# A change to a kernel

A Trainium2 kernel in raw Bass for eight cores. Each change is traced through the code before it is run; then its result is given, and at the end why.

## The inputs

The reference program's inputs, by name, type and shape, before any split over the cores:

~~~text
L0_attn_x: float32 [4, 2048, 2048]
L0_attn_Wq: float32 [2048, 1024]
L0_attn_Wk: float32 [2048, 1024]
L0_attn_Wkg1: float32 [2048, 16]
L0_attn_Wkg2: float32 [16, 1024]
L0_attn_bkg2: float32 [1024]
L0_attn_Wv: float32 [2048, 2048]
L0_attn_Wg: float32 [2048, 2048]
L0_attn_bg: float32 [2048]
L0_attn_Wo: float32 [2048, 2048]
L0_ffn_w_gate: float32 [8192, 2048]
L0_ffn_w_up: float32 [8192, 2048]
L0_ffn_w_down: float32 [2048, 8192]
~~~

## The kernel

This version passes the check below. Parts that the changes do not touch are left out, as marked.

~~~python
import contextlib
import numpy as np
import concourse.bass as bass
import concourse.mybir as mybir
from concourse.bass_utils import run_bass_kernel_spmd
F32 = mybir.dt.float32
BF16 = mybir.dt.bfloat16
FP16 = mybir.dt.float16
FP8 = mybir.dt.float8e4
I8T = mybir.dt.int8
U16 = mybir.dt.uint16
AF = mybir.ActivationFunctionType
OP = mybir.AluOpType
AX = mybir.AxisListType
D = 2048
H = 8
DV = 256
CH = 128
TOK = 1024
NCH = TOK // CH
GA = 512
CPG = GA // CH
NG = TOK // GA
I8 = 8192
EPS = 1e-5
LN16 = float(np.log(16.0))
CW2 = float(1.0 / np.sqrt(2048.0))
CW8 = float(1.0 / np.sqrt(8192.0))
def hadamard(n):
    h = np.array([[1.0]], np.float32)
    while h.shape[0] < n:
        h = np.block([[h, h], [h, -h]])
    return np.ascontiguousarray(h, np.float32)
def tile_cols(w, m=128):
    di, no = w.shape
    t = w.reshape(di // 128, 128, no // m, m).transpose(2, 1, 0, 3)
# ... lines 37 to 43 stand in the diff
    def __init__(self, h, sem):
        self.h, self.sem, self.n, self.last, self.met = h, sem, {}, None, {}
    def __call__(self, instr, sem=None):
        sem = self.sem if sem is None else sem
        self.n[sem.name] = self.n.get(sem.name, 0) + 1
        self.last = (sem, self.n[sem.name])
        instr.then_inc(sem, 1)
        return self.last
    def wait(self):
        if self.last:
            self.h.wait_ge(*self.last)
    def need(self, tok):
        if tok and self.met.get(tok[0].name, 0) < tok[1]:
            self.met[tok[0].name] = tok[1]
            self.h.wait_ge(*tok)
def gate_up_order():
    alone, both = list(range(NS)), list(range(NS, 64))
    steps = [("g", oc, (0,)) for oc in alone] + [("g", oc, (0, 1)) for oc in both]
    for i, b in enumerate(both):
        steps.append(("u", b, (0, 1)))
        steps += [("u", a, (0,)) for a in alone if a * len(both) // NS == i]
    steps.append(("g", 0, (1,)))
    for oc in alone[1:]:
        steps += [("g", oc, (1,)), ("u", oc - 1, (1,))]
    return steps + [("u", NS - 1, (1,))]
STEPS_GU = gate_up_order()
NGU = len(STEPS_GU)
DN1, DNJ, LAST = NGU + 48, NGU + 96, NGU + 106
NSTEP = NGU + 112
def unit_table():
    table, k = [], 0
    for kind, oc, grps in STEPS_GU:
        table.append([(k + i, g) for i, g in enumerate(grps)])
        k += len(grps)
    return table, k
UNITS, NUNIT = unit_table()
LAST_UNIT = [max(k for us in UNITS for k, g in us if g == gg) for gg in range(2)]
FIRST_UP = min(s for s in range(NGU) if STEPS_GU[s][0] == "u")
FIRST_1 = min(s for s in range(NGU) if 1 in STEPS_GU[s][2])
# ... lines 83 to 89 stand in the diff
        self.job, self.of, self.stored, self.nstore, self.nload = None, None, False, 0, 0
class Early:
    def __init__(self, what):
        self.what, self.job, self.stored, self.nstore = what, None, True, 0
class Job:
    def __init__(self, n, what, entry, pos, eng, count, slot, prev):
        self.n, self.what, self.entry, self.pos = n, what, entry, pos
        self.eng, self.count, self.slot, self.prev, self.early = eng, count, slot, prev, None
        self.nth = prev.nth + 1 if prev else 1
        self.col = 64 * (what[0] == "u") + what[1]
def entry_table():
    ents, at_step, jobs, first = [], [], [], {}
    count, last, turn = {"a": 0, "v": 0, "t": 0}, {}, [0]
    sums = iter([(kind, i) for kind in "gud" for i in range(64)])
    sums_left = {"g": 64, "u": 64, "d": 64}
    JOB, COPY, EARLY = 3.0, 0.76, list(range(8)) + list(range(10, 48, 5))
    def add_job(what, entry, eng, slots):
        count[eng] += 1
        slot = slots[turn[0] % len(slots)]
        turn[0] += 1
        jobs.append(Job(len(jobs), what, entry, entry.i if entry else len(ents) - 1, eng, count[eng],
                        slot, last.get(slot)))
        last[slot] = jobs[-1]
    def add_sum(eng, slots):
        what = next(sums)
        sums_left[what[0]] -= 1
        add_job(what, None, eng, slots)
    def add_early(what, slots):
        first[what] = Early(what)
        add_job(what, None, "t", slots)
        jobs[-1].early, first[what].job = first[what], jobs[-1]
    def add(what, step, slots):
        e = Entry(len(ents), what, step)
        ents.append(e)
        if what in first:
            e.of = first[what]
            e.of.stored = True
        else:
            first[what] = e
            add_job(what, e, "t", slots)
            e.job = jobs[-1]
        return e
    for eng in SUMS_ATT:
# ... lines 133 to 139 stand in the diff
        at_step.append(add((kind, oc), s, slots))
        dma = max(dma, pe - 8.0) + (JOB + COPY * (oc < NS) if new else COPY)
        pe = max(pe, dma - 8.0) + 3.45 * len(grps) + (
            0.45 if LAST_1[0] + LEAD[0] <= s < LAST_1[0] + LEAD[0] + 32 else 0.0)
        dma += 0.4 * len(grps) * (kind == "u") + 0.76 * (LAST_1[0] + 2 <= s < LAST_1[0] + 34)
        n = 0
        while n < len(grps) and s >= NS + 2:
            if sums_left["u"] and (dma + JOB <= pe or sums_left["u"] > FIRST_UP - 6 - s):
                add_sum("a", slots)
                dma += JOB
            elif sums_left["d"] and not sums_left["u"] and dma + JOB <= pe:
# ... lines 151 to 157 stand in the diff
            else:
                break
            n += 1
    for s in range(112):
        at_step.append(add(("d", s % 48 if s < 96 else s - 48), NGU + s, (0, 1, 2, 7)))
    ns, nl, ne = [0] * RING, [0] * RING, [0] * 8
    for j in jobs:
        if j.early:
            ne[j.slot] += 1
            j.early.nstore = ne[j.slot]
    for e in ents:
        if e.stored:
            ns[e.slot] += 1
            e.nstore = ns[e.slot]
        if e.of is not None:
            nl[e.slot] += 1
            e.nload = nl[e.slot]
    return ents, at_step, jobs
ENTS, ENT_AT, JOBS = entry_table()
SUMS, FJOBS = JOBS[:len(SUMS_ATT)], JOBS[len(SUMS_ATT):]
def sums_done(kind, eng):
# ... lines 179 to 185 stand in the diff
def copies_after(step):
    return [e for e in ENTS if e.of is not None and ENTS[e.i - RING].step + 1 == step]
STEP_SUM = [None] + [1 + max(s for s in range(NGU) for j in jobs_of_step(s)
# ... lines 189 to 195 stand in the diff
        self.t_stats, self.t_xh, self.t_tr = prep or ([], [], [])
        self.had = [t_had + q for q in range(nq)]
        self.out = [nq + q if q < rot else q - rot for q in range(nq)]
        free = [x for x in range(nq + 4) if x not in self.out]
        free = sorted(free, key=lambda x: (x < nq, x)) if rot < nq else free
        spare, self.M, self.A = free[0], free[1], free[2:4]
        idx, self.pairs = list(self.out), []
        def rec(lo, m):
            nonlocal spare
            if m == 1:
                return
            rec(lo, m // 2)
            rec(lo + m // 2, m // 2)
            for i in range(m // 2):
                a, b = lo + i, lo + m // 2 + i
                sa, sb = idx[a], idx[b]
                self.pairs.append((sa, sb, spare, lo + m - 1, m == nq))
                idx[a], spare = spare, sa
        rec(0, nq)
        self.idx, self.spare = idx, spare
        self.finals = [x for p in self.pairs if p[4] for x in (p[2], p[1])]
        self.free = [spare, self.M] + self.A
# ... lines 218 to 239 left out
        self.t_col = t + (3 if n else 2)
        self.t_bc = t + (4 if n else 3)
        t = self.t_bc
# ... lines 243 to 253 left out
            vb, ab = vfree(t), afree(t)
        self.t_end = t
class Long:
    def __init__(self, n, last, base):
        nq = 16
        self.n, self.nq, self.idx = n, nq, list(range(nq))
        self.t_stats, self.t_xh, self.t_tr, self.pairs = [], [], [], []
        self.spare, self.M, self.A = nq, nq + 1, [nq + 2, nq + 3]
        self.free = [self.spare, self.M] + self.A
        self.b_bc, self.b_q = base
        self.t_load = last + 2
        self.had = [last + LEAD[n - 2] + q for q in range(2 * nq)]
        self.t_abs = [None] * nq
        self.t_max = [None] + [self.had[2 * j + 1] + 1 for j in range(1, nq)]
        self.t_fold = max(self.t_max[-1], STEP_SUM[2]) + 1
        self.t_col = self.t_fold + (3 if n == 2 else 2)
        self.t_bc = self.t_fold + (5 if n == 2 else 3)
        self.t_q = [self.t_bc + i for i in range(nq)]
        self.t_qc = list(self.t_q)
        t = self.t_qc[-1] + 1
        self.t_end = t
XF = [
# ... lines 276 to 283 stand in the diff
x0.t_abs, x0.t_max, x0.t_fold, x0.t_col, x0.t_bc = [None] * 4, [None, -10, -10, -10], -9, -5, -4
# ... lines 285 to 292 stand in the diff
        for g in grps if kind == "u" else ():
            first.setdefault(s + LAG, []).append((g, oc))
            done[g, oc // 4] = s + LAG + 1
    for (g, q), s in sorted(done.items(), key=lambda x: (x[1], x[0])):
        saves.setdefault(s, []).append((g, q))
    u = 48
    for s in range(NSTEP):
        for g, oc in first.get(s, ()):
            unit["first", g, oc] = u
            u += 1
        for x in XF[2:]:
            if s in x.had:
                unit["second", x.n - 2, s - x.had[0]] = u
# ... lines 306 to 314 stand in the diff
    return (u // 4, u % 4) if u < 8 else (2 + u % 2, (u - 8) // 2)
RU, B4, n_ru, n_b4 = {}, {}, 0, 0
for d in range(5):
    for c in range(NCH):
        us = [("v", d, c)] + ([("s", d, 0), ("s", d, 1)] if c == 1 else []) if d < 4 else []
        for u in us + ([("g", d - 1, c)] if d else []):
            RU[u] = n_ru
            n_ru += 1
        bs = [("k", d - 1, c // 2 + 1)] if d and c in (0, 2, 4) else []
        bs += [("k", d, 0)] if d < 4 and c == 6 else []
        for b in bs + ([("o", 2 * (d - 2) + (c - 4) // 2, c % 2)] if d >= 2 and c >= 4 else []):
            B4[b] = n_b4
            n_b4 += 1
for h, vh in ((6, 0), (6, 1), (7, 0), (7, 1)):
    B4[("o", h, vh)] = n_b4
    n_b4 += 1
def pj(g, j):
    return 15 - j if g else j
def build():
    nc = bass.Bass("TRN2", target_bir_lowering=False)
    din = lambda name, shape: nc.dram_tensor(name, shape, F32, kind="ExternalInput").ap()
    x_own = din("x_own", [TOK, D])
# ... lines 337 to 350 left out
    tern_gu = nc.dram_tensor("tern_gu", [2 * NS * 128, D], FP8, kind="Internal").ap()
    tern_d = nc.dram_tensor("tern_d", [64 * 128, D], FP8, kind="Internal").ap()
    hid_d = [nc.dram_tensor(f"hid{g}", [I8, GA], FP16, kind="Internal").ap() for g in range(NG)]
    x1_d = nc.dram_tensor("x1_d", [TOK, D], BF16, kind="Internal").ap()
    top = contextlib.ExitStack()
    RA = lambda name, shape, dt: top.enter_context(nc.sbuf_tensor(name, shape, dt))
    SEM = lambda name: top.enter_context(nc.semaphore(name))
# ... lines 358 to 365 left out
    rstdo = RA("rstdo", [128, 2 * NCH], F32)
# ... lines 367 to 382 left out
    KB = 1024
    O_X, O_R, O_P0, O_K, O_Q0, O_Q1 = 0, 32 * KB, 64 * KB, 96 * KB, 128 * KB, 144 * KB
    O_W, O_M = 160 * KB, 184 * KB
    assert BASE + O_M + 20 * KB <= nc.sbuf_usable_end
# ... lines 387 to 389 left out
    x_res = AT("x_res", [128, NCH, D], BF16, O_X)
# ... lines 391 to 401 left out
    xh_pre = AT("xh_pre", [128, NCH, D], BF16, O_K)
    kp = AT("kp", [128, NCH, 1024], BF16, O_Q0)
# ... lines 404 to 416 left out
    dl = AT("dl", [128, H * NCH], F32, O_M + 19 * KB + 512)
    bso = AT("bso", [128, 2 * NCH, 6], F32, O_M + 18 * KB)
    mvo = AT("mvo", [128, 2 * NCH, 2], F32, O_M + 18 * KB + 512)
    idb_t, mask_t = im_t[:, 0:128], im_t[:, 128:256]
    kq = AT("kq", [128, H, NCH, 2, CH], BF16, O_K)
    o_h = AT("o_h", [128, H, NCH, DV], FP16, O_K)
    wq_s = [AT(f"wq_s{i}", [128, 16, 128], BF16, O_Q0 + 4 * KB * i) for i in range(4)]
    gkln = AT("gkln", [128, 1024], FP16, O_Q1)
    gkc = AT("gkc", [128, NCH, CH], F32, O_Q1 + 2 * KB)
    e1 = [AT(f"e1_{i}", [128, 1024], BF16, O_Q1 + (6, 12)[i] * KB) for i in range(2)]
    e3 = [AT(f"e3_{i}", [128, 1024], BF16, O_Q1 + (8, 14)[i] * KB) for i in range(2)]
    rmask = AT("rmask", [128, NCH, CH], FP16, O_Q1 + 10 * KB)
# ... lines 429 to 432 left out
    v_p = AT("v_p", [128, NCH, 2 * DV], BF16, O_M)
# ... lines 434 to 438 left out
    a_t = [AT(f"a_t{c}", [128, D], FP16, O_M + 4 * KB * c) for c in range(CPG)]
# ... lines 440 to 448 left out
    XQ_DST = [[quad(xq[g], q) for q in range(4)] for g in range(2)] + [
        [SLOTS[2 + g][XF[2 + g].idx[q]].bitcast(BF16) for q in range(16)] for g in range(2)]
    y_t = [[SLOTS[2 + g][XF[2 + g].free[c]] for c in range(CPG)] for g in range(2)]
    late = [SLOTS[2][XF[2].idx[q]] for q in range(16)]
# ... lines 453 to 483 left out
    s_av, s_ar, s_x1 = SEM("attn_var"), SEM("attn_rstd"), SEM("x1_ready")
    s_wab, s_wav = SEM("weight_abs"), SEM("weight_abs_vector")
    s_sr, s_sm, s_sc2 = SEM("stat_red"), SEM("stat_mm"), SEM("stat_scale")
    s_x1s, s_x1l = SEM("x1_saved"), [SEM(f"x1_loaded{i}") for i in range(5)]
# ... lines 488 to 504 left out
    def used(step):
        if step < NGU:
            return s_gu, UNITS[step][-1][0] + 1
        d = step - NGU
        if d % 16 == 15:
            return s_dnb, (d // 16 + 1) * 4
        assert step < LAST
# ... lines 512 to 522 left out
    def wait_job(h, j):
        if j.early:
            h.wait_ge(s_es[j.slot], 16 * j.early.nstore)
        else:
            h.wait_ge({"a": s_wab, "v": s_wav, "t": s_ter}[j.eng], j.count)
# ... lines 528 to 534 left out
    def copy_of(what):
        kind, i = what
# ... lines 537 to 556 left out
    def tensor_program(t):
# ... lines 558 to 643 left out
        for q in range(32):
# ... lines 645 to 649 left out
            elif q == 1:
                t.wait_ge(s_kpe[1], 8)
            for c in range(NCH):
                mm = t.matmul(out=ps[q % 4][:, 0:512], lhsT=xh_pre[:, c, j * 128:(j + 1) * 128],
                              rhs=kp[:, c, half * 512:(half + 1) * 512], start=(c == 0),
                              stop=(c == NCH - 1))
# ... lines 656 to 693 left out
        def bank_free(r):
            if r >= 3:
                t.wait_ge(s_re, r - 2)
            elif r == 0:
# ... lines 698 to 746 left out
        def o_transposes(h, vh):
# ... lines 748 to 750 left out
            for c in range(NCH):
# ... lines 752 to 778 left out
        for d in range(5):
            e, f = d - 1, d - 2
            for c in range(NCH):
# ... lines 782 to 798 left out
        def wo_part(G, u, js):
            cb, ci = wo_order(G, u)
            for j in js:
                mm = t.matmul(out=ps[u % 4][:, 0:512],
                              lhsT=P_T[G][:, pj(G, j), ci * 128:(ci + 1) * 128],
                              rhs=wo_s[cb][:, j, :], start=(j == 0), stop=(j == 15))
            if js[-1] == 15:
                mm.then_inc(s_wm, 1)
        def wo_unit(G, u):
            if G == 0 and u in (4, 8, 9):
                t.wait_ge(s_wo[wo_order(G, u)[0]], 16)
            t.wait_ge(s_we, 16 * G + u - 3)
            wo_part(G, u, range(16))
# ... lines 812 to 815 left out
        for ci in range(CPG):
            wo_part(0, ci, range(12))
# ... lines 818 to 822 left out
        for ci in range(CPG):
            wo_part(0, ci, range(12, 16))
        def weight_sums(n):
            t.wait_ge(s_sr, n + 1)
            t.wait_ge(s_oe, 4 * NCH) if n == 0 else t.wait_ge(s_bcc, 4 if n == 1 or DOWN_FIRST else 5)
# ... lines 828 to 831 left out
        def prep_transposes(x, c):
            t.wait_ge(s_xh, x.n * CPG + c + 1)
            if x.n == 0 and c == 0:
                t.wait_ge(s_b4e, n_b4)
                t.wait_ge(s_tu, 7 * H)
                t.wait_ge(s_oe, 4 * NCH)
# ... lines 838 to 872 left out
        def max_transposes(x):
# ... lines 874 to 876 left out
            t.wait_ge(s_sc2, (1, 1, 3 if DOWN_FIRST else 2, 3)[x.n])
# ... lines 878 to 888 left out
        def beside(step):
            for g, oc in FIRST_AT.get(step, ()):
                first_pass(g, oc, [k for k, gg in UNITS[step - LAG] if gg == g][0])
            for x in XF:
# ... lines 893 to 897 left out
                elif step in x.had:
                    second_pass(x.n - 2, step - x.had[0])
                if step == x.t_col:
                    max_transposes(x)
                if step == x.t_bc:
                    broadcast(x, 0)
                if step == x.t_bc + 1 and x.n < 2:
# ... lines 905 to 910 left out
        def gate_up(step):
            e = ENT_AT[step]
            wait_tile(e)
            for k, g in UNITS[step]:
                t.wait_ge(s_gue, k - 3) if k >= 4 else t.wait_ge(s_we, 29 + k)
                for j in range(16):
                    if j % 4 == 0 and step in (0, FIRST_1):
# ... lines 918 to 921 left out
        def down_part(step, g, tok, bank):
            k4 = (step - NGU) % 16
            w = tq[ENT_AT[step].slot][:].rearrange("p j c -> p (j c)")
# ... lines 925 to 931 left out
        def down(step):
            b, k4 = (step - NGU) // 16, (step - NGU) % 16
            wait_tile(ENT_AT[step])
            if b in (0, 3):
                t.wait_ge(s_xq, 8 + 16 * (b // 3) + k4 + 1)
            for g in range(2) if b == 6 else (b // 3,):
                for tok in range(CPG):
                    if k4 == 0 and b == 0:
                        t.wait_ge(s_gue, NUNIT - 3 + tok)
                    elif k4 == 0 and b != 3:
                        t.wait_ge(s_dev, 4 * (0, 0, 1, 2, 2, 3, 4 + g)[b] + tok + 1)
                    mm = down_part(step, g, tok, tok + 4 * (b in (3, 5) or g and b == 6))
                    if k4 == 15:
                        mm.then_inc(s_dnb, 1)
            if k4 < 15:
                mm.then_inc(s_dn, 1)
        def down_last():
            for g in range(2):
                for tok in range(CPG):
                    for step in range(LAST, NSTEP):
                        if g == 0 and tok == 0:
                            wait_tile(ENT_AT[step])
                        mm = down_part(step, g, tok, 4 * g + tok)
                    mm.then_inc(s_dnb, 1)
        for step in range(WO0 + 4, 0):
            if step == WO0 + 6:
                weight_sums(0)
            beside(step)
            wo_unit(step >= WO1, step - (WO1 if step >= WO1 else WO0))
# ... lines 961 to 967 stand in the diff
    def vector_program(v):
        own = Own(v, own_v)
        for tile in (t1p[0], t1p[1], t1o):
            v.memset(tile[:], 1.0)
        for i, val in enumerate(CVALS):
            ms = v.memset(cst_t[:, i:i + 1], val)
        ms.then_inc(s_set, 1)
        def x_stats(n):
            v.wait_ge(s_xin[n % 2], 16 * (n // 2 + 1))
            if n >= 1:
                own.wait()
            for i in range(4):
                own(v.bn_stats(out=bst[:, 0, 6 * i:6 * i + 6],
                               in_=xin[n % 2][:, i * 512:(i + 1) * 512]))
            own.wait()
            if n >= 2:
                v.wait_ge(s_lx, n - 1)
            own(v.bn_aggr(out=mvx[:, n % 2, :], in_=bst[:, 0, :]), s_lv)
        def x_norm(n):
            v.wait_ge(s_lr, n + 1)
            if n >= 10:
                v.wait_ge(s_xtp, 2 * (n - 1))
# ... lines 990 to 1003 left out
        sums = iter([j for j in SUMS if j.eng == "v"])
# ... lines 1005 to 1060 left out
        for h in range(H):
# ... lines 1062 to 1073 left out
            v.tensor_tensor(out=kq[:, h, :, 0, :], in0=kq[:, h, :, 0, :],
                            in1=e3[h % 2][:].rearrange("p (c f) -> p c f", c=NCH),
# ... lines 1076 to 1133 left out
        def o_aggr(e):
# ... lines 1135 to 1137 left out
            for n in range(2 * NCH):
                own(v.bn_aggr(out=mvo[:, n, :], in_=bso[:, n, :]), s_ov if n == 2 * NCH - 1 else None)
        def o_norm(e, part):
            v.wait_ge(s_or, e + 1)
            for n in range(NCH * part, NCH * part + NCH):
# ... lines 1143 to 1145 left out
                own(i, s_on if n == 2 * NCH - 1 else None)
# ... lines 1147 to 1153 left out
        for d in range(5):
            e, f = d - 1, d - 2
            for c in range(NCH):
# ... lines 1157 to 1165 left out
                    block(e, c // 2 + 1)
                if d < 4 and c == 6:
                    block(d, 0)
                if f >= 0 and c >= 4:
                    gate_o(2 * f + (c - 4) // 2, c % 2)
                if d < 4 and c == 7:
                    state_bf(d, 0)
                if f >= 0 and c == 0:
                    o_stats(f, 7)
                    o_aggr(f)
                if e >= 0:
                    gates(e, c)
                    if c >= 1:
                        o_stats(e, c - 1)
                if f >= 0 and c in (1, 2):
                    o_norm(f, c - 1)
        o_stats(3, 7)
        o_aggr(3)
        o_norm(3, 0)
        o_norm(3, 1)
        for h in (6, 7):
            gate_o(h, 0)
            gate_o(h, 1)
# ... lines 1189 to 1201 stand in the diff
            v.wait_ge(s_xl[G], 16)
            own.need(tok)
            own(v.tensor_tensor(out=x_res[:, 4 * G + ci, :], in0=x_res[:, 4 * G + ci, :], in1=a[:],
                                op=OP.add), s_x1)
        def weight_sums(n):
            lo = 64 * (n == 1)
            v.wait_ge(s_wab, sums_done("gud"[n], "a"))
            v.wait_ge(s_wav, sums_done("gud"[n], "v"))
            if n:
                v.wait_ge(s_sm, n)
            own(v.tensor_reduce(out=sred[:, 0:1], in_=scol[:, lo:lo + 64], axis=AX.X, op=OP.add), s_sr)
        def weight_scales(n):
            col = slice(n, n + 1)
            v.wait_ge(s_sm, n + 1)
            own(v.tensor_scalar(out=s_col[:, col], in0=ps[7][:, 0:1], scalar1=1.0 / (D * I8),
                                scalar2=EPS, op0=OP.mult, op1=OP.max))
            own.wait()
            own(v.tensor_scalar(out=s127[:, col], in0=s_col[:, col], scalar1=1.0 / 127.0,
                                scalar2=None, op0=OP.mult, op1=OP.bypass))
            own(v.reciprocal(out=is_col[:, col], in_=s_col[:, col]), s_sc2)
        weight_sums(0)
        bank7, max16 = ps[7], psh[7]
        written = [{} for _ in XF]
        scaled = [None] * len(XF)
        def clamp(e):
            v.wait_ge(s_wsc, e.job.count)
            wait_slot(v, e)
            if e.i in (2, 4):
                v.wait_ge(s_x1, CPG + e.i // 2)
# ... lines 1231 to 1244 left out
        def xhat(x, c):
# ... lines 1246 to 1248 left out
            v.tensor_scalar(out=xh[c], in0=x_res[:, x.n * CPG + c, :], scalar1=mv[:, c, 0:1],
# ... lines 1250 to 1349 left out
        def final_stats(g, cb, toks):
            for c in toks:
                v.wait_ge(s_dev, (24 if cb == 3 else g * 12 + 4 * cb) + (4 * g if cb == 3 else 0) + c + 1)
                own(v.bn_stats(out=bsty[g][:, c, 6 * cb:6 * cb + 6],
                               in_=y_t[g][c][:, cb * 512:(cb + 1) * 512]))
                if cb == 3:
# ... lines 1356 to 1368 left out
        def beside(step):
            for x in XF:
                for c, at in enumerate(x.t_stats):
                    if at == step:
                        x1_sum(x.n, c)
                        own.wait()
                        stats(x_res[:, x.n * CPG + c, :], c)
# ... lines 1376 to 1388 left out
                if step == x.t_bc + 1 and x.n == 1:
# ... lines 1390 to 1393 left out
        def maxima(step):
            for x in XF[2:]:
# ... lines 1396 to 1398 left out
            for x in XF:
# ... lines 1400 to 1410 left out
        def gate_up(step):
            kind, oc, _ = STEPS_GU[step]
            if step == FIRST_C:
                v.wait_ge(s_x1s, 16 * NCH)
            if step >= FIRST_C and kind == "g" and oc in (0, 8, 16):
                wait_job(v, [j for j in JOBS if j.slot == 3 + oc // 8][-1])
            if step in (FIRST_UP, NGU - 1):
# ... lines 1418 to 1424 left out
                    pending.append((n_gate[0], P, tok))
                    n_gate[0] += 1
                    silu(1)
                else:
                    own.need(silu_at[0])
                    own(v.scalar_tensor_tensor(out=P, in0=ps[k % 4][:, 0:512], scalar=s127[:, 1:2],
                                               in1=P, op0=OP.mult, op1=OP.mult), s_gue)
        for step in range(WO0, 0):
            if step == -10:
                clamp(jobs_of_step(-1)[0].entry)
            beside(step)
            maxima(step)
            if step == WO0 + 7:
                weight_scales(0)
            for i in FIRST_CLAMP.get(step, ()):
                clamp(jobs_of_step(-1)[i].entry)
            wo_stats(int(step >= WO1), step - (WO1 if step >= WO1 else WO0))
        for step in range(NSTEP):
            beside(step)
            if step == 0:
                bcast_copy(XF[0], 1)
                own.wait()
# ... lines 1447 to 1453 stand in the diff
            maxima(step)
            for j in jobs_of_step(step):
                if j.entry:
                    clamp(j.entry)
                elif j.early:
                    clamp_early(j.early)
            if step < NGU:
                continue
            d = step - NGU - 17
            if d >= 0 and d % 16 == 0:
                final_stats(d // 48, d // 16 % 3, range(CPG))
        for g in range(NG):
            for c in range(CPG):
                final_stats(g, 3, (c,))
                final_sum(g, c)
    def scalar_program(s):
        own = Own(s, own_a)
        s.wait_ge(s_set, 1)
        sums = iter([j for j in SUMS if j.eng == "a"])
        def weight_abs(j):
            job_loaded(s, j)
            w = wfb[j.slot][:]
# ... lines 1476 to 1480 left out
        def x_rstd(n):
# ... lines 1482 to 1487 left out
            own(s.activation(out=rstdx[:, n % 2:n % 2 + 1], in_=rstdx[:, n % 2:n % 2 + 1],
                             func=AF.Exp, scale=-0.5), s_lr)
# ... lines 1490 to 1498 left out
        def gate_ln(n, half):
            w = 2 * n + half
            s.wait_ge(s_zm, w + 1)
            own(s.activation(out=ps[6][:, 0:512], in_=ps[6][:, 0:512], func=AF.Exp, scale=-1.0))
# ... lines 1503 to 1507 left out
        def decay(n, half):
# ... lines 1509 to 1512 left out
            elif half == 0 and n >= 2:
                s.wait_ge(s_kpe[0], n - 1)
            s.activation(out=dec_of(n, half)[:], in_=ps[2 + half][:, 0:512], func=AF.Exp,
                         scale=-1.0 / 16.0, bias=-LN16).then_inc(s_dec, 1)
# ... lines 1517 to 1531 left out
        for n in range(8):
# ... lines 1533 to 1547 left out
            elif n >= 3:
# ... lines 1549 to 1561 left out
        def gate_own(h):
# ... lines 1563 to 1567 left out
            for half in range(2):
                own(s.activation(out=ps[4 + half][:, 0:512], in_=ps[4 + half][:, 0:512],
                                 func=AF.Exp, scale=-1.0))
# ... lines 1571 to 1575 left out
        def decays(h):
# ... lines 1577 to 1580 left out
            own(s.activation(out=e1[h % 2][:], in_=flat, func=AF.Exp, scale=-1.0 / 16.0))
            own(s.activation(out=e3[h % 2][:], in_=flat, func=AF.Exp, scale=1.0 / 16.0, bias=-LN16))
            s.activation(out=dl[:, 8 * h:8 * h + 8], in_=gkc[:, :, CH - 1], func=AF.Exp,
                         scale=-1.0 / 16.0).then_inc(s_e, 1)
        for m in range(16):
# ... lines 1586 to 1593 left out
            elif m >= 3 and m not in (6, 10):
# ... lines 1595 to 1611 left out
                s.wait_ge(s_ked, H)
            s.activation(out=P_T[half][:, pj(half, 2 * h + oc), :], in_=ps[r % 3][:, 0:512],
                         func=AF.Sigmoid, bias=bg_c[:, 2 * h + oc:2 * h + oc + 1]
                         ).then_inc(s_sig2, 1)
        def o_rstd(e):
            s.wait_ge(s_ov, e + 1)
            own(s.activation(out=rstdo[:], in_=mvo[:, :, 1], func=AF.Ln, bias=EPS))
            own.wait()
            own(s.activation(out=rstdo[:], in_=rstdo[:], func=AF.Exp, scale=-0.5), s_or)
        for d in range(5):
            e, f = d - 1, d - 2
            for c in range(NCH):
                if e >= 0 and not (d == 4 and c == 7):
                    o_copy(e, c)
                if f >= 0 and c == 1:
                    o_rstd(f)
                if d == 4 and c == 6:
                    o_copy(e, 7)
                if e >= 0:
                    gate_sig(e, c)
                sum_some((1, 2, 1, 1, 1, 2, 1, 0)[c] if 0 < d < 4 else 1 if d == 0 else c < 5)
        o_rstd(3)
        def wo_copy(G, u):
# ... lines 1635 to 1642 stand in the diff
        def wo_rstd(n):
            s.wait_ge(s_av, n + 1)
            col = slice(n % 4, n % 4 + 1)
            own(s.activation(out=rstdw[:, col], in_=mvw[:, col, 1], func=AF.Ln, bias=EPS))
            own.wait()
            own(s.activation(out=rstdw[:, col], in_=rstdw[:, col], func=AF.Exp, scale=-0.5), s_ar)
        bank16 = psh[4:7]
        def scale(j):
            job_loaded(s, j)
            m = "gud".index(j.what[0])
            s.wait_ge(s_sc2, m + 1)
            w = wfb[j.slot][:]
            s.activation(out=w.bitcast(I8T)[:, 0:D], in_=w, func=AF.Copy,
                         scale=is_col[:, m:m + 1]).then_inc(s_wsc, 1)
        def final_rstd(g, c):
            s.wait_ge(s_fv, 4 * g + c + 1)
            r, m = (rstd, rstdw)[g][:, c:c + 1], (mv, mvw)[g][:, c, 1:2]
            own(s.activation(out=r, in_=m, func=AF.Ln, bias=EPS))
            own.wait()
            own(s.activation(out=r, in_=r, func=AF.Exp, scale=-0.5), s_fr)
        def evacuate(g, tok, cb, bank):
            s.activation(out=y_t[g][tok][:, cb * 512:(cb + 1) * 512], in_=ps[bank][:, 0:512],
                         func=AF.Copy, scale=deq8[g][:, tok:tok + 1]).then_inc(s_dev, 1)
        def load_copy(e):
            wait_slot(s, e)
            wait_stored(s, e.of)
            s.dma_start(out=tq[e.slot][:].rearrange("p j c -> p (j c)").bitcast(BF16),
                        in_=copy_of(e.what).bitcast(BF16)).then_inc(s_tl[e.slot], 16)
        def prep_rstd(x, c):
# ... lines 1672 to 1676 left out
            own(s.activation(out=rstd[:, c:c + 1], in_=rstd[:, c:c + 1], func=AF.Exp, scale=-0.5), s_pr)
# ... lines 1678 to 1714 left out
        def beside_first(step):
            for g, oc in FIRST_AT.get(step, ()):
                first_out(g, oc)
            for x in XF:
# ... lines 1719 to 1721 left out
                for c, at in enumerate(x.t_tr):
                    if at == step:
                        transposed(x, c)
                if step in x.had and x.n < 2:
                    hadamard_out(x, step - x.had[0])
                elif step in x.had:
                    second_out(x.n - 2, step - x.had[0])
            for g, q in SAVE_AT.get(step, ()):
                save_hidden(g, q)
        def beside_last(step):
            for x in XF:
                for j in range(x.nq):
                    if x.t_abs[j] == step:
                        absolute(x, j)
                for i in range(x.nq):
                    if x.t_qc[i] == step:
                        widen(x, i)
        for step in range(WO0, 0):
            beside_first(step)
            if step == -12:
                sum_some(1)
            wo_copy(int(step >= WO1), step - (WO1 if step >= WO1 else WO0))
# ... lines 1744 to 1766 stand in the diff
                        s.wait_ge(s_gue, k + 1)
                        if n_gate >= 4:
                            s.wait_ge(s_sg, n_gate - 3)
                        s.activation(out=sig_scr[n_gate % 4][:], in_=P2[g][:, STEPS_GU[step][1], :],
                                     func=AF.Sigmoid).then_inc(s_sig, 1)
                        n_gate += 1
            elif (step - NGU) % 16 == 15 and step < DNJ:
                b = (step - NGU) // 16
                for tok in range(CPG):
# ... lines 1776 to 1783 stand in the diff
        for g in range(NG):
            for tok in range(CPG):
                s.wait_ge(s_dnb, 24 + 4 * g + tok + 1)
                evacuate(g, tok, 3, 4 * g + tok)
                final_rstd(g, tok)
    def gpsimd_program(p):
        p.wait_ge(s_kf, 16)
        p.tensor_copy(out=im_t[:], in_=k_f[:, 0:256]).then_inc(s_kc, 1)
        p.tensor_copy(out=wkg1_t[:].rearrange("p j c -> p (j c)"), in_=k_f[:, 512:768]
                      ).then_inc(s_kc, 1)
        p.tensor_copy(out=UL[:], in_=k_f[:, 256:512]).then_inc(s_kc, 1)
        p.wait_ge(s_kg, 16)
        p.tensor_copy(out=wkg2_t[:], in_=wkg2_f[:]).then_inc(s_kc, 1)
        p.wait_ge(s_kc, 4)
        p.tensor_tensor(out=wkg2_t[64:65, :], in0=wkg2_f[64:65, :], in1=wkg2_t[64:65, :],
                        op=OP.subtract).then_inc(s_kc, 1)
        p.dma_start(out=hi_t[:], in_=c_hf).then_inc(s_hi, 16)
        def load_wq(h):
            if h >= 4:
                p.wait_ge(s_qm, 2 * (h - 4) + 2)
            p.dma_start(out=wq_s[h % 4][:], in_=wq[h * 128:(h + 1) * 128, :].rearrange(
                "p (j c) -> p j c", j=16)).then_inc(s_wq[h % 4], 16)
# ... lines 1806 to 1828 left out
        load_wv(1)
        p.wait_ge(s_rm, RU[("s", 1, 1)] + 1)
        load_wv(2)
        load_wg(2)
        load_wg(3)
        load_wv(3)
        load_wg(4)
        load_wg(5)
        load_wo(1)
        p.wait_ge(s_rm, RU[("s", 3, 1)] + 1)
        load_wo(0)
        load_wg(6)
        load_wg(7)
        p.wait_ge(s_b4, B4[("o", 3, 1)] + 1)
        load_wo(2)
        def load_res(g):
            p.dma_start(out=x_res[:, CPG * g:CPG * (g + 1), :],
                        in_=x_own.rearrange("(c p) f -> p c f", p=128)[:, CPG * g:CPG * (g + 1), :]
                        ).then_inc(s_xl[g], 16)
        p.wait_ge(s_rm, RU[("v", 3, 7)] + 1)
        load_res(0)
        p.wait_ge(s_b4, n_b4)
        load_wo(3)
        p.wait_ge(s_rm, n_ru)
        load_res(1)
        for c in range(NCH):
            p.wait_ge(s_x1, c + 1)
            p.dma_start(out=x1_d[c * 128:(c + 1) * 128, :], in_=x_res[:, c, :]).then_inc(s_x1s, 16)
        def store_tile(j):
            e = j.entry
            if e and e.stored:
                p.wait_ge(s_ter, j.count)
                p.dma_start(out=copy_of(e.what), in_=tq[e.slot][:].rearrange("p j c -> p (j c)")
                            ).then_inc(s_st[e.slot], 16)
            elif j.early:
                p.wait_ge(s_ter, j.count)
                p.dma_start(out=copy_of(j.what), in_=early_tile(j.early)
                            ).then_inc(s_es[j.slot], 16)
        def load_hidden(g, o):
            if o < 2:
                p.wait_ge(s_hst[g], 16 * 16)
            else:
                p.wait_ge(s_hbe, HB["second", g, 4 * (o - 2)] + 2)
            p.dma_start(out=P2[g][:, 8 * o:8 * o + 8, :],
                        in_=hid_d[g].rearrange("(p t) f -> p t f", t=64)[:, 8 * o:8 * o + 8, :]
                        ).then_inc(s_hld[o], 16)
        for step in range(-1, NSTEP):
            for x in XF[2:]:
                for o in range(8):
                    if step == (x.t_load if o < 2 else x.had[4 * (o - 2)] + 2):
                        load_hidden(x.n - 2, o)
            for j in jobs_of_step(step):
                store_tile(j)
    def sync_program(y):
        def load_x(n):
            c = x_chunk(n)
            if n >= 2:
                y.wait_ge(s_lx, n - 1)
            src = x_pre if n < 8 else x_own
            y.dma_start(out=xin[n % 2][:], in_=src[c * 128:(c + 1) * 128, :]
                        ).then_inc(s_xin[n % 2], 16)
        src = {"g": wgt, "u": wut, "d": wdt}
        seen = set()
        def load_job(j):
            if j.prev:
                wait_job(y, j.prev)
            elif j.slot < 3:
                y.wait_ge(s_wk[(j.slot + 3) % 2], (j.slot + 3) // 2 + 1)
            if j.slot not in seen and 3 <= j.slot < 7:
                y.wait_ge(s_x1s, 16 * NCH)
                y.wait_ge(s_xh, 8)
            if j.slot not in seen and j.slot == 7:
# ... lines 1901 to 1903 left out
            kind, i = j.what
# ... lines 1905 to 1935 left out
            load_x(n)
            for _ in range(2 if n == 12 else 3):
                load_job(JOBS[njob])
                njob += 1
        while njob < len(SUMS):
            load_job(JOBS[njob])
            njob += 1
        while njob < len(JOBS):
            load_job(JOBS[njob])
            njob += 1
        def load_x1(g, c):
            r = (g * CPG + c) * 128
            y.dma_start(out=x1_t[g][c], in_=x1_d[r:r + 128, :]).then_inc(s_x1l[g * (1 + c)], 16)
        def store_y(g, c):
            r = (g * CPG + c) * 128
            for h in range(2):
                y.wait_ge(s_fo, (g * CPG + c) * 2 + h + 1)
                y.dma_start(out=y_out[r:r + 128, h * 1024:(h + 1) * 1024], in_=out_t[4 * g + c][h]
                            ).then_inc(s_yst[c % 2], 16)
        y.wait_ge(s_x1s, 16 * NCH)
        y.wait_ge(s_ter, JOBS[-1].count)
        for c in range(CPG):
# ... lines 1958 to 1964 stand in the diff
        for c in range(CPG):
            store_y(1, c)
        for i in range(2):
            y.wait_ge(s_yst[i], 32 * CPG)
    with top:
        block = top.enter_context(nc.Block())
        block.tensor(tensor_program)
        block.vector(vector_program)
        block.scalar(scalar_program)
        block.gpsimd(gpsimd_program)
        block.sync(sync_program)
    return nc
_NC_CACHE = {}
def stage_shared(inp):
    f = lambda a: np.ascontiguousarray(np.asarray(a, dtype=np.float32))
    jj, ii = np.meshgrid(np.arange(128), np.arange(128), indexing="ij")
    eye = np.eye(128, dtype=np.float32)
    had = hadamard(128) * np.float32(HS)
    after = (jj > ii).astype(np.float32)
    bias = f(inp["L0_attn_bkg2"]).reshape(1, 1024)
    wkg2 = np.zeros((65, 1024), np.float32)
    wkg2[0:16] = f(inp["L0_attn_Wkg2"])
# ... lines 1987 to 2034 left out
~~~

## The check

Each version is built for the chip and then run in the instruction-level simulator with its race detector on. The run must end, and the outputs must be finite and agree with the reference within bounds. A version can fail by a data race, a semaphore race, a deadlock, NaN or inf, wrong values, a read of memory that it has not written, or a refusal by the build. The simulator fills memory that was never written with NaN and refuses most reads of bytes that still belong to an earlier tile.

## Change 1, to the kernel above

~~~diff
--- before.py
+++ after.py
@@ -37,7 +37,7 @@
     return np.ascontiguousarray(t.reshape(no // m * 128, di // 128 * m))
 HS = 0.125
 WO0, WO1 = -32, -16
-NS = 26
+NS = 28
 RING = 6
 SUMS_ATT = "av" * 5 + "v" * 14 + "a" * (10 + 8 + 40 + 10)
 class Own:
@@ -83,7 +83,7 @@
 FIRST_C = max(s for s in range(NGU) if 0 in STEPS_GU[s][2]) + 1
 LAG = 3
 LAST_1 = [FIRST_C - 1 + LAG, NGU - 1 + LAG]
-LEAD = [8, 6]
+LEAD = [10, 6]
 class Entry:
     def __init__(self, i, what, step):
         self.i, self.slot, self.what, self.step = i, i % RING, what, step
@@ -133,7 +133,7 @@
         add_sum(eng, (0, 1, 2))
     pe, dma, nd, sd = 0.0, 0.0, 0, None
     for s, (kind, oc, grps) in enumerate(STEPS_GU):
-        slots = (0, 1, 2, 3, 4, 5) if 10 <= s < FIRST_C - 2 else (0, 1, 2)
+        slots = (0, 1, 2, 3, 4, 5) if 13 <= s < FIRST_C - 2 else (0, 1, 2)
         if FIRST_C - 2 <= s < FIRST_C + 24:
             slots = (0, 1, 2, 4, 5) if s < FIRST_C + 8 else (0, 1, 2, 5)
         new = (kind, oc) not in first
@@ -151,7 +151,7 @@
                 add_sum("a", slots)
                 dma += JOB
                 sd = s
-            elif nd < len(EARLY) and sd and not sums_left["d"] and s > sd + 3 and dma + JOB + COPY <= pe:
+            elif nd < len(EARLY) and sd and not sums_left["d"] and s > sd + 5 and dma + JOB + COPY <= pe:
                 add_early(("d", EARLY[nd]), slots)
                 nd += 1
                 dma += JOB + COPY
@@ -179,7 +179,7 @@
     return max([j.count for j in JOBS if j.eng == eng != "t" and
                 "gud".index(j.what[0]) <= "gud".index(kind)], default=0)
 def upto(step):
-    return ENT_AT[min(max(step + 3, min(step + 5, 12)), NSTEP - 1)].i + 1
+    return ENT_AT[min(max(step + 3, min(step + 6, 13)), NSTEP - 1)].i + 1
 def jobs_of_step(step):
     lo = upto(step - 1) if step > -1 else 0
     return [j for j in FJOBS if lo <= j.pos < upto(step)]
@@ -189,7 +189,7 @@
                              if j.eng != "t" and j.what[0] == kind) for kind in "ud"]
 for m in (1, 2):
     assert min(s for s in range(NSTEP) for j in jobs_of_step(s)
-               if j.what[0] == "gud"[m] and j.eng == "t") > STEP_SUM[m] + 1
+               if j.what[0] == "gud"[m] and j.eng == "t") > STEP_SUM[m] + 3
 class Transform:
     def __init__(self, n, nq, rot, t_had, vfree, afree, base, prep=None, lag=1):
         self.n, self.nq = n, nq
@@ -276,8 +276,8 @@
     Transform(0, 4, 4, -13, lambda t: 9.0, lambda t: 9.0, (8, 0, 0, 0, 0, 0),
               ([-22 + 2 * c for c in range(4)], [-21 + 2 * c for c in range(4)],
                [-20 + 2 * c for c in range(4)]), 0),
-    Transform(1, 4, 4, 6, lambda t: 2.0, lambda t: 1.7, (32, 4, 0, 0, 2, 4),
-              ([-12, -3, -2, 0], [1, 1, 2, 3], [2, 3, 4, 5])),
+    Transform(1, 4, 4, 9, lambda t: 2.0, lambda t: 1.7, (32, 4, 0, 0, 2, 4),
+              ([-12, -3, -2, 1], [0, 2, 3, 4], [4, 6, 7, 8])),
     Long(2, LAST_1[0], (4, 8)),
     Long(3, LAST_1[1], (5, 24))]
 x0 = XF[0]
@@ -285,8 +285,9 @@
 x0.t_q, x0.t_qc = [-7] * 4, [-4, -3, -2, -1]
 VCOL, VBC = [x.t_col for x in XF], [x.t_bc for x in XF]
 VCOL[0], VBC[0] = -8, -7
-FIRST_SCALE = {-11: [0], -10: [1], -7: [2], -6: [3], -1: [4]}
-FIRST_CLAMP = {-9: [1], -6: [2, 3], -1: [4]}
+FIRST_SCALE = {-11: [0], -10: [1], -7: [2], -6: [3], -1: [4, 5]}
+FIRST_CLAMP = {-9: [1], -6: [2, 3], -1: [4, 5]}
+A_OF = (0, 1, 3, 2)
 def pass_table():
     first, saves, unit, done = {}, {}, {}, {}
     for s, (kind, oc, grps) in enumerate(STEPS_GU):
@@ -306,9 +307,9 @@
                 u += 2
     return first, saves, unit
 FIRST_AT, SAVE_AT, HB = pass_table()
-assert XF[0].t_end <= 0 and XF[1].t_end < FIRST_1 and STEP_SUM[1] > XF[1].t_bc + 2
-DOWN_FIRST = STEP_SUM[2] + 2 < XF[2].t_col
-assert DOWN_FIRST or XF[2].t_bc + 2 < STEP_SUM[2] and STEP_SUM[2] + 2 < NGU
+assert XF[0].t_end <= 0 and XF[1].t_end <= FIRST_1 and STEP_SUM[1] > XF[1].t_bc + 2
+DOWN_FIRST = STEP_SUM[2] + 4 < XF[2].t_col
+assert DOWN_FIRST or XF[2].t_bc + 2 < STEP_SUM[2] and STEP_SUM[2] + 4 < NGU
 def wo_order(G, u):
     if G:
         return u % 4, u // 4
@@ -961,7 +962,7 @@
         for step in range(LAST):
             beside(step)
             for n in (1, 2):
-                if step == STEP_SUM[n] + 1:
+                if step == STEP_SUM[n] + 3:
                     weight_sums(n)
             gate_up(step) if step < NGU else down(step)
         down_last()
@@ -1189,13 +1190,13 @@
         def wo_stats(G, u):
             cb, ci = wo_order(G, u)
             v.wait_ge(s_we, 16 * G + u + 1)
-            a = a_t[ci]
+            a = a_t[A_OF[ci] if G else ci]
             own(v.bn_stats(out=bstw[:, ci, 6 * cb:6 * cb + 6], in_=a[:, cb * 512:(cb + 1) * 512]))
             if cb == 3:
                 own.wait()
                 own(v.bn_aggr(out=mvw[:, ci, :], in_=bstw[:, ci, :]), s_av)
         def x1_sum(G, ci):
-            a = a_t[ci]
+            a = a_t[A_OF[ci] if G else ci]
             v.wait_ge(s_ar, 4 * G + ci + 1)
             tok = own(v.tensor_scalar(out=a[:], in0=a[:], scalar1=mvw[:, ci, 0:1],
                                       scalar2=rstdw[:, ci:ci + 1], op0=OP.subtract, op1=OP.mult))
@@ -1447,7 +1448,7 @@
             for n in (1, 2):
                 if step == STEP_SUM[n]:
                     weight_sums(n)
-                if step == STEP_SUM[n] + 1:
+                if step == STEP_SUM[n] + 3:
                     weight_scales(n)
             if step < NGU:
                 gate_up(step)
@@ -1635,8 +1636,8 @@
             cb, ci = wo_order(G, u)
             s.wait_ge(s_wm, 16 * G + u + 1)
             if G and cb == 0:
-                s.wait_ge(s_x1, ci + 1)
-            s.activation(out=a_t[ci][:, cb * 512:(cb + 1) * 512],
+                s.wait_ge(s_x1, A_OF[ci] + 1)
+            s.activation(out=a_t[A_OF[ci] if G else ci][:, cb * 512:(cb + 1) * 512],
                          in_=ps[u % 4][:, 0:512], func=AF.Copy).then_inc(s_we, 1)
             if cb == 3 and (G == 0 or ci == 0):
                 wo_rstd(4 * G + ci)
@@ -1744,23 +1745,27 @@
             if step < -13 and step % 2:
                 sum_some(1)
             beside_last(step)
+            if step in (-6, -1):
+                wo_rstd(4 + (1 if step == -6 else 2))
             for i in FIRST_SCALE.get(step, ()):
                 scale(jobs_of_step(-1)[i])
-            if step in (-6, -1):
-                wo_rstd(4 + (1 if step == -6 else 2))
         n_gate = 0
         for step in range(NSTEP):
+            for e in copies_after(step):
+                load_copy(e)
             if step == 0:
+                for j in jobs_of_step(0):
+                    scale(j)
                 wo_rstd(4 + 3)
             beside_first(step)
-            for j in jobs_of_step(step):
+            for j in jobs_of_step(step) if step else ():
                 if j.entry:
                     scale(j)
                 elif j.eng == "a":
                     weight_abs(j)
             if step == 0:
                 prep_rstd(XF[1], 3)
-                s.wait_ge(s_x1, 7)
+                s.wait_ge(s_x1, NCH)
             if step < NGU:
                 if STEPS_GU[step][0] == "g":
                     for k, g in UNITS[step]:
@@ -1776,8 +1781,6 @@
                     s.wait_ge(s_dnb, b * 4 + tok + 1)
                     evacuate(b // 3, tok, b % 3, tok + 4 * (b in (3, 5)))
             beside_last(step)
-            for e in copies_after(step):
-                load_copy(e)
             for j in jobs_of_step(step):
                 if j.early:
                     scale(j)
@@ -1958,7 +1961,7 @@
             load_x1(0, c)
         for c in range(CPG):
             store_y(0, c)
-            if c == 2:
+            if c == 1:
                 y.wait_ge(s_dnb, 24 + CPG)
                 for c1 in range(CPG):
                     load_x1(1, c1)
~~~

### Trace

1. Hunks in order.
- NS 26→28, LEAD[0] 8→10, extra job slots from s=13, early jobs from sd+6: static tables.
- `upto` to `min(step + 6, 13)`: how far ahead tiles are scaled and clamped into the six tq slots.
- Asserts and `weight_sums`/`weight_scales` move to STEP_SUM+3: s_sm, s_sc2, ps[7].
- XF[1]: t_had 6→9, t_stats to [-12,-3,-2,1], t_xh to [0,2,3,4], t_tr to [4,6,7,8].
- FIRST_SCALE/FIRST_CLAMP gain index 5. A_OF swaps a_t[2] and a_t[3] in the second half (s_we, s_x1).
- Scalar order: wo_rstd before scale, load_copy at step start, step-0 scale first, s_x1 wait 7→8.
- Sync: `load_x1(1, ...)` after c==1 instead of c==2.

2. Tables. With NS=28 there are 28+36 gate steps, then 64 up steps, so FIRST_UP=64 and FIRST_C=128. The tail adds 1+54+1, so NGU=184; FIRST_1=28. SUMS_ATT has 10+14+68=92 jobs, which leaves 36 u sums and 64 d sums. The forced rule `sums_left["u"] > FIRST_UP - 6 - s` ends the u sums by s=58. A job at pos s falls in step s-3, so STEP_SUM[1] is at most 56. The first u tile job is at 61, and 61 > 59 holds.

3. Do the d asserts hold? Estimating dma against pe, the d sums end near s=164, so STEP_SUM[2] is about 162. XF[2].t_max[-1] is 127+3+10+31+1=172, so t_fold is 173 and t_col 176; 166 < 176 makes DOWN_FIRST true and the assert short-circuits. An early job comes no sooner than job step sd+3, against STEP_SUM[2]+3 = sd+1. That passes. The exact XF[1].t_end depends on lines left out.

4. A_OF. Second-half chunk ci=2 goes into a_t[3], guarded by `s.wait_ge(s_x1, A_OF[ci] + 1)` = 4, the count reached after x1_sum(0,3) has read a_t[3]. Chunk 3 goes into a_t[2] with wait 3. `wo_stats` and `x1_sum` use the same index under G. The order is u=8..11 for ci=2, after x1_sum(0,3) at step -16. Closed by that wait.

5. The first clamps. upto(-1): max(2, min(5,13))=5, so entries 0..5 belong to step -1, which matches FIRST_SCALE indices 0..5 and the clamps at -10, -9, -6, -6, -1, -1. Entry 4 waits `s_x1 >= CPG + 2` = 6, made at step -3. Entry 5 is clamped next on the same queue, behind that wait. No slot is reused yet. Closed.

6. upto(0): max(3, min(6,13))=6, so jobs_of_step(0) holds the job of entry 6. Its slot is 6 % RING = 0, the slot of entry 0. Before the change, upto(0) ended at entry 5 and entry 6 belonged to step 1. Now slot 0 is reused one step earlier. Steps 1..7 take entries 7..13, each on the slot of entry s.

7. Who still reads slot 0 at vector step 0? The tensor engine's step 0, which vector gate_up(0) already follows. Also the store: entry 0 is ("g", 0), which occurs again at step 128 for group 1, so `e.of.stored = True`. GpSimd's `store_tile` issues `p.dma_start(out=copy_of(e.what), in_=tq[e.slot]...)` with s_st[0] += 16. The clamp of entry 6 overwrites those bytes, so it needs that completion. `wait_slot(v, e)` stands before the write in `clamp`; its body is left out, but it is the slot guard that `load_copy` also uses, and no printed wait elsewhere protects the store's read. DMA reads are ordered by their completion semaphore, as the Trainium skill's DMA page says.

8. When can GpSimd issue the store of entry 0? Its queue first runs
`for c in range(NCH): p.wait_ge(s_x1, c + 1)` with the eight x1_d stores, and only afterwards the loop `for step in range(-1, NSTEP)` with `store_tile(j)`. So no tile store is issued before s_x1 = 8.

9. Who makes s_x1 = 8? `x1_sum(1, 3)` is the only source of the eighth increment; x1_sum(0,0..3) give 1..4 and x1_sum(1,0..2) give 5..7 at steps -12, -3, -2. Vector `beside` runs it when `at == step`, and t_stats[3] is now 1. So the eighth increment comes from vector step 1.

10. Vector step 0 by hand: beside(0) with xhat of chunk 0; bcast_copy; gate_up(0) for one unit; maxima; then `for j in jobs_of_step(step): if j.entry: clamp(j.entry)` for entry 6. That wait needs s_st[0] = 16. The store sits behind GpSimd's wait for s_x1 = 8, and s_x1 = 8 sits behind this clamp on the same vector queue. Is there any escape? Vector is in order, GpSimd's waits are in program order, and the store of entry 0 is issued from nowhere else. The cycle is closed: vector step 0 → s_st[0] → GpSimd → s_x1 → vector step 1. Under the old numbers t_stats[3]=0 put x1_sum(1,3) in beside(0), and entry 6 was clamped at step 1, so the cycle did not exist.

11. Scalar step 0. `scale` of entry 6 first, then wo_rstd(7), which supplies s_ar = 8, then prep_rstd(XF[1],3), which needs vector step 1's statistics, then `s_x1 >= 8`. The printed part of vector gate_up(0) appends one pending gate and calls silu(1); the body of silu is left out, but it appears to keep one pending. This alone would advance to vector step 1, were it not for step 10.

12. load_copy at step start. `copies_after(step)` picks entries whose slot's earlier tile belonged to step-1, so the scalar waits on tensor step-1 after finishing its own step-1. Tensor step-1 uses scalar results of earlier steps in the printed lines. No cycle is found here. Moving the reload of group 1's x1 to c==1 in sync depends on the placement of x1_t, which is left out.

13. Weight scales at STEP_SUM+3: tensor and vector move together, and s_sr n+1 is still produced earlier at STEP_SUM. The ps[7] order is kept by the widened DOWN_FIRST test. Closed.

14. Weighing. The certain finding is the circle of steps 6 to 10: two moves, tile clamps one step earlier and the eighth x1 sum one step later, cross each other around GpSimd's in-order queue. It depends on no timing. Its one unseen link is the store wait inside `wait_slot`; without it the clamp would race with the store, so a pass would be hard to explain either way. The forecast is that the run stops early in the gate/up phase with vector, GpSimd and soon the other engines waiting.

Verdict before the run: it deadlocks (chance of passing: 6 in 100).

### Result

The version deadlocked.

~~~text
DeadlockException: Deadlock detected!
simulate(): machine quiescent with 5 timeline(s) still parked — deadlock:
  Core 0: DVE waits for PL, PL waits for DVE.
  Core 0: DVE is stuck at I-13778 (EventSemaphore, just before kernel.py:1232): tern_stored0 (Sem205) is 0 and must be >= 16. PL I-19168 (DMACopy, kernel.py:1864) would add 16, but comes 3 instructions after I-19165, where PL is stuck; 14 more instructions would add to it.
  Core 0: PL is stuck at I-19165 (EventSemaphore, just before kernel.py:1859): x1_ready (Sem180) is 7 and must be >= 8. DVE I-13784 (TensorTensor, kernel.py:1205) would add 1, but comes 6 instructions after I-13778, where DVE is stuck.
  Core 0: PE is stuck at I-4753 (EventSemaphore, just before kernel.py:920): gu_evacuated (Sem218) is 1 and must be >= 2. DVE I-13793 (TensorTensor, kernel.py:1424) would add 1, but comes 15 instructions after I-13778, where DVE is stuck; 254 more instructions would add to it.
  Core 0: SP is stuck at I-19654 (EventSemaphore, just before kernel.py:1908): weight_ternary (Sem201) is 6 and must be >= 7. DVE I-13779 (TensorScalarPtr, kernel.py:1232) would add 1, but comes 1 instruction after I-13778, where DVE is stuck; 185 more instructions would add to it.
  Core 0: ACT is stuck at I-16780 (EventSemaphore, just before kernel.py:1676): prep_var (Sem224) is 7 and must be >= 8. DVE I-13791 (BNStatsAggregate, kernel.py:1245) would add 1, but comes 13 instructions after I-13778, where DVE is stuck.
~~~

## Trying a fix

Step 10 found it: DVE at the clamp needs tern_stored0 16, PL needs x1_ready 8 and reads 7. Of the two crossing moves, only `t_stats[3]` = 1 need go; at 0, `x1_sum(1, 3)` again precedes that clamp, and the longer `upto` stays.

~~~diff
--- before.py
+++ after.py
@@ -278,5 +278,5 @@
                [-20 + 2 * c for c in range(4)]), 0),
     Transform(1, 4, 4, 9, lambda t: 2.0, lambda t: 1.7, (32, 4, 0, 0, 2, 4),
-              ([-12, -3, -2, 1], [0, 2, 3, 4], [4, 6, 7, 8])),
+              ([-12, -3, -2, 0], [0, 2, 3, 4], [4, 6, 7, 8])),
     Long(2, LAST_1[0], (4, 8)),
     Long(3, LAST_1[1], (5, 24))]
~~~

Vector `beside(0)` needs s_ar = 8, which scalar step 0 supplies by `wo_rstd(7)` after scaling entry 6, whose load waits for the clamp of entry 3 at step -6. GpSimd then stores entry 0 and the clamp goes on. `prep_rstd(XF[1], 3)` has its statistics in the same step, as before the change. The tables do not move. The risk is a second fault, hidden so far, in the later x1 reload or the left-out transform lines. Chance of passing: 82 in 100.

The patched version passed the check.

The run confirms that putting `x1_sum(1, 3)` back into vector step 0 breaks the circle, though not on a chip. No hidden fault showed. It is a cure: the eighth s_x1 increment again precedes the first clamp that needs a store. It gives up the one-step delay of chunk 3's statistics and keeps the rest of the change. The GpSimd loop of x1_d stores ahead of `store_tile` was another place to mend.

## Why change 1 failed

A wait holds everything behind it on an in-order queue, so a store cannot free a ring slot while an earlier wait on the same queue needs an increment from behind the clamp that reuses that slot. The rule comes from the code and the message. Before the change, the last x1 sum came in `beside` ahead of every clamp that reused a slot. A chip would hang too (not run).

The trace in hindsight. The forecast was right. Steps 6 to 10 decided it. The result settles the doubt of step 7: the unprinted `wait_slot` does wait for the store's semaphore. It also bears out step 11, since ACT is parked on prep_var. Step 3's "about 162" is an estimate. Steps 12 and 13 rest partly on left-out lines, as does silu in step 11. The first run stopped before the later steps they discuss; the patched version ran through them and passed.

To carry over. When a schedule change reuses a ring slot earlier or delays another producer, list what stands ahead of that slot's store on the storing engine's in-order queue, and check that none of its waits needs an increment issued after the reuse.
